# A change to a kernel

A Trainium2 kernel in raw Bass. Each change is traced through the code before it is run; then its result is given, and at the end why.

## The inputs

From the reference program:

~~~python
kernel_name = 'mk_gnn_resnorm_d4_gnn_r8_589de8'
~~~

The reference program's inputs, by name, type and shape:

~~~text
x: float32 [6250, 128]
src: int32 [206250]
dst: int32 [206250]
edge_weight: float32 [206250]
edge_weight1: float32 [206250, 1]
L0_gnn_query_kernel: float32 [128, 128]
L0_gnn_query_bias: float32 [128]
L0_gnn_key_kernel: float32 [128, 128]
L0_gnn_key_bias: float32 [128]
L0_gnn_kernel: float32 [128, 128]
L0_gnn_bias: float32 [128]
L1_gnn_theta_w: float32 [128, 128]
L1_gnn_phi_w: float32 [128, 128]
L1_gnn_fc1_w: float32 [128, 128]
L1_gnn_bn0_g: float32 [128]
L1_gnn_bn0_b: float32 [128]
L1_gnn_bn1_g: float32 [128]
L1_gnn_bn1_b: float32 [128]
L2_gnn_W: float32 [128, 128]
L2_gnn_b: float32 [128]
L2_gnn_gamma: float32 [128]
L2_gnn_beta: float32 [128]
L3_gnn_W1: float32 [128, 128]
L3_gnn_b1: float32 [128]
L3_gnn_W2: float32 [128, 128]
L3_gnn_b2: float32 [128]
~~~

## The kernel

This version passes the check below. Parts that the changes do not touch are left out, as marked.

~~~python
from contextlib import ExitStack
import concourse.bass as bass
from concourse import mybir
F32 = mybir.dt.float32
BF16 = mybir.dt.bfloat16
I32 = mybir.dt.int32
I16 = mybir.dt.int16
U32 = mybir.dt.uint32
U8 = mybir.dt.uint8
ALU = mybir.AluOpType
ACT = mybir.ActivationFunctionType
AX = mybir.AxisListType.X
P = 128
# ... lines 14 to 16 left out
G = 4
GE = G * P
# ... lines 19 to 26 left out
        self.NB1 = (self.NB + 2) // 2 * 2
# ... lines 28 to 43 left out
        self.eng, self.sem, self.n = eng, sem, 0
# ... lines 45 to 65 left out
    def sb(name, cols, dt=F32, parts=P):
        return ctx.enter_context(nc.sbuf_tensor(name, [parts, cols], dt))
    def ps(name, cols, dt=F32):
        return ctx.enter_context(nc.psum_tensor(name, [P, cols], dt))
    def sem(name, own=False):
        if own:
            return k["sems"].ctx.enter_context(nc.semaphore(name))
        taken.append(k["sems"].take(name))
        return taken[-1]
    ctx.push(lambda et, ev, tb: None if et else (k["sems"].hand_back(taken) if taken else None))
    return sb, ps, sem
def phase_constants(nc, s, x_in, k):
    with ExitStack() as ctx:
        sb, ps, sem = scope(nc, ctx, k)
# ... lines 80 to 84 left out
        with nc.Block() as block:
# ... lines 86 to 92 left out
            def _(dve):
# ... lines 94 to 99 left out
                c.go(nc.vector.tensor_copy(k["iota_2"][:, :], f2[:, :]))
# ... lines 101 to 109 left out
                c.go(nc.vector.tensor_scalar(k["before"][:, 3 * P:], ff[:, :], col, None, ALU.is_lt))
                c.step(nc.vector.tensor_scalar(k["after"][:, :], ff[:, :], col, None, ALU.is_gt))
# ... lines 112 to 123 left out
def phase_sort_input(nc, s, z, k, a, key_in, other_in, weight_in, tag):
    with ExitStack() as ctx:
        sb, ps, sem = scope(nc, ctx, k)
# ... lines 127 to 159 left out
        with nc.Block() as block:
# ... lines 161 to 188 left out
            def _(dve):
# ... lines 190 to 235 left out
                if not z.LT:
                    dve.wait_ge(nxt_in, 16)
                    c.step(nc.vector.tensor_tensor(nxt[:, :], nxt[:, :], kf[:, :], ALU.is_lt))
                    nc.vector.tensor_reduce(bad[:, :], nxt[:, :], AX, ALU.add).then_inc(bad_made, 1)
# ... lines 240 to 259 left out
def one_hot(nc, k, out, n, values, t0):
    return nc.vector.tensor_tensor(out[:, :].rearrange("p (v t) -> p v t", t=8),
                                   k["iota_8"][:, 0:8 * n].rearrange("p (v t) -> p v t", t=8),
                                   values[:, bass.ds(t0, 8)].unsqueeze(1).broadcast_to([P, n, 8]), ALU.is_equal)
def of_tile(t, j):
    return t[:, :].rearrange("p (v t) -> p v t", t=8)[:, :, j]
class Histogram:
    def __init__(self, nc, s, k, a, sb, ps, sem, tag):
# ... lines 268 to 271 left out
        self.made = [sem(f"onehot_made{u}") for u in range(2)]
# ... lines 273 to 277 left out
    def vector_half(self, dve, i, u):
# ... lines 279 to 281 left out
        one_hot(self.nc, self.k, self.hi1[u], self.s.NB1, self.a["hi"], t0).then_inc(self.made[u], 1)
# ... lines 283 to 289 left out
    def tensor_half(self, pe, i, u):
        pe.wait_ge(self.made[u], i)
# ... lines 292 to 297 left out
def phase_block_counts(nc, s, z, k, a, tag):
    NB1, W = s.NB1, 16 * s.NB1
    with ExitStack() as ctx:
        sb, ps, sem = scope(nc, ctx, k)
        R = range(2)
# ... lines 303 to 305 left out
        made, used = [sem(f"bc_made{u}") for u in R], [sem(f"bc_used{u}") for u in R]
        ready, done, out = sem("bc_ready"), sem("bc_done"), sem("bc_out")
        n = z.TT // 16
        iota = k["iota_8"][:, 0:8 * NB1].rearrange("p (v t) -> p v t", t=8).unsqueeze(1).broadcast_to([P, 2, NB1, 8])
        def hot(u, t0):
            return nc.vector.tensor_tensor(hi1[u][:, :].rearrange("p (m v t) -> p m v t", m=2, t=8), iota,
                                           a["hi"][:, bass.ds(t0, 16)].rearrange("p (m t) -> p m t", t=8).unsqueeze(2)
                                           .broadcast_to([P, 2, NB1, 8]), ALU.is_equal).then_inc(made[u], 1)
# ... lines 314 to 317 left out
        with nc.Block() as block:
            @block.vector
            def _(dve):
# ... lines 321 to 325 left out
                with dve.Fori(0, n // 2) as i:
                    for u in R:
                        dve.wait_ge(used[u], i + 1)
                        hot(u, (i * 2 + u) * 16)
                for u in range(n % 2):
                    dve.wait_ge(used[u], n // 2 + 1)
                    hot(u, (n - 1) * 16)
                dve.wait_ge(done, 1)
                nc.vector.tensor_reduce(a["in_block"][:, :], tot[:, :].rearrange("p (b t) -> p b t", t=8), AX, ALU.add).then_inc(out, 1)
# ... lines 335 to 337 left out
            def _(pe):
                pe.wait_ge(ready, 2)
                nc.tensor.matmul(tot[:, :], zero_b[:, 0:P], zero_b[:, :], start=True, stop=False)
                with pe.Fori(0, n // 2) as i:
                    for u in R:
                        pe.wait_ge(made[u], i + 1)
                        add(u)
                for u in range(n % 2):
                    pe.wait_ge(made[u], n // 2 + 1)
# ... lines 347 to 374 left out
def phase_offsets(nc, s, z, k, a, L, tag):
    with ExitStack() as ctx:
        sb, ps, sem = scope(nc, ctx, k)
        NB1 = s.NB1
# ... lines 379 to 390 left out
        with nc.Block() as block:
# ... lines 392 to 402 left out
                nc.tensor.matmul(p1[:, NB1:2 * NB1], k["after"][:, :], a["counts"][:, :], start=True, stop=True).then_inc(sums, 1)
# ... lines 404 to 409 left out
            def _(dve):
# ... lines 411 to 431 left out
                if not z.LT:
# ... lines 433 to 445 left out
                    for n, (b0, b1) in enumerate(block_shares(s)):
                        c.step(nc.vector.tensor_reduce(m[:, n:n + 1], run[:, b0:b1], AX, ALU.add))
# ... lines 448 to 450 left out
                for q in range(z.GC):
                    c.step(nc.vector.tensor_scalar(m[:, 0:s.NB], gend[:, 0:s.NB], gid[:, q:q + 1], None, ALU.is_le))
                    c.step(nc.vector.tensor_reduce(gb[:, q:q + 1], m[:, 0:s.NB], AX, ALU.add))
# ... lines 454 to 459 left out
def phase_positions(nc, s, z, k, a, tag, counted=None):
    with ExitStack() as ctx:
        sb, ps, sem = scope(nc, ctx, k)
        tally = Histogram(nc, s, k, counted, sb, ps, sem, tag + "c") if counted else None
        NB1 = s.NB1
# ... lines 465 to 470 left out
        sel, base = [sb(f"sel{h}" + tag, 4 * NB1) for h in range(2)], [sb(f"base{h}" + tag, 4) for h in range(2)]
# ... lines 472 to 479 left out
        S = {n: [sem(f"{n}{h}") for h in lots] for n in ("krow_in", "oh_turned", "oh_copied", "looked", "counted", "summed", "pos_ready", "ranked")}
        made = [sem(f"q_made{u}") for u in range(2)]
# ... lines 482 to 488 left out
        with nc.Block() as block:
            @block.sync
            def _(sp):
                with if_needed(sp), sp.Fori(1, n + 2) as i:
                    for h in lots:
                        sp.wait_ge(S["ranked"][h], i)
# ... lines 495 to 497 left out
            def _(dve):
                def build(i, u):
                    t0 = (i - 1) * 16 + u * 8
                    for h in (2 * u, 2 * u + 1):
                        dve.wait_ge(S["looked"][h], i)
                    one_hot(nc, k, lo1[u], P, a["lo"], t0)
                    one_hot(nc, k, hi1[u], NB1, a["hi"], t0).then_inc(made[u], 1)
                    for h in (2 * u, 2 * u + 1):
                        dve.wait_ge(S["krow_in"][h], i * 16)
                        for j in range(4):
                            t = t0 + (h % 2) * 4 + j
                            last = nc.vector.scalar_tensor_tensor(
                                out=same[h][:, j * 4 * P:(j * 4 + j + 1) * P], in0=krow[h][:, 0:(j + 1) * P],
                                scalar=a["key"][:, bass.ds(t, 1)], in1=k["before"][:, (3 - j) * P:],
                                op0=ALU.is_equal, op1=ALU.mult, accum_out=rank[h][:, j:j + 1])
                        last.then_inc(S["ranked"][h], 1)
                def select(i, h):
# ... lines 515 to 519 left out
                    nc.vector.tensor_tensor(sel[v][:, :].rearrange("p (j b) -> p j b", j=4), look[v][:, :].rearrange("p (j b) -> p j b", j=4),
                                            hi1[h // 2][:, :].rearrange("p (b t) -> p t b", t=8)[:, v * 4:v * 4 + 4, :], ALU.mult
                                            ).then_inc(S["summed"][h], 1)
                def total(i, h):
                    v = h % 2
                    dve.wait_ge(S["summed"][h], i * 3 - 2)
                    nc.vector.tensor_reduce(base[v][:, :], sel[v][:, :].rearrange("p (j b) -> p j b", j=4), AX, ALU.add
                                            ).then_inc(S["summed"][h], 1)
                def add_rank(i, h):
                    v = h % 2
                    dve.wait_ge(S["summed"][h], i * 3 - 1)
                    dve.wait_ge(S["ranked"][h], i + 1)
# ... lines 532 to 538 left out
                with if_needed(dve):
                    for h in lots:
                        dve.sem_inc(S["ranked"][h], 1)
# ... lines 542 to 544 left out
                    build(1, 0)
                    build(1, 1)
                    if counted:
                        tally.vector_start(dve)
                    with dve.Fori(1, n + 1) as i:
                        for u in range(2):
# ... lines 551 to 554 left out
                            total(i, h0)
                            select(i, h1)
                            add_rank(i, h0)
                            total(i, h1)
# ... lines 559 to 561 left out
                            build(i + 1, u)
# ... lines 563 to 582 left out
            def _(pe):
                with if_needed(pe):
                    if counted:
                        tally.tensor_start()
                    with pe.Fori(1, n + 1) as i:
                        for h in lots:
                            u, v = h // 2, h % 2
                            pe.wait_ge(made[u], i)
# ... lines 591 to 620 left out
def phase_lists(nc, s, z, k, a, L, tag):
    with ExitStack() as ctx:
        sb, ps, sem = scope(nc, ctx, k)
# ... lines 624 to 629 left out
        with nc.Block() as block:
# ... lines 631 to 673 left out
            def _(dve):
# ... lines 675 to 678 left out
                c.step(nc.vector.tensor_tensor(pgj(L["place"]), r4[:, :, :, 0], base[:, :].unsqueeze(2).broadcast_to([P, z.NGS, G]),
# ... lines 680 to 695 left out
    def sb(name, cols, dt=F32, parts=P):
        return ctx.enter_context(nc.sbuf_tensor(name + tag, [parts, cols], dt))
# ... lines 698 to 707 left out
def pair_hot(nc, out, iota, n, values, pairs):
    return nc.vector.tensor_tensor(out.rearrange("p (q v t) -> p q v t", q=pairs, t=2),
                                   iota[:, 0:2 * n].rearrange("p (v t) -> p v t", t=2).unsqueeze(1).broadcast_to([P, pairs, n, 2]),
                                   values.rearrange("p (q t) -> p q t", t=2).unsqueeze(2).broadcast_to([P, pairs, n, 2]), ALU.is_equal)
def of_pair(out, n, j):
    return out.rearrange("p (q v t) -> p q v t", v=n, t=2)[:, j // 2, :, j % 2]
# ... lines 714 to 723 left out
        def sb(name, cols, dt=F32, parts=P):
            return ctx.enter_context(nc.sbuf_tensor(name, [parts, cols], dt))
# ... lines 726 to 751 left out
    return ((rounds_of(eng, L, z) + 1) >> 1).with_bounds(min_val=1, max_val=z.NGS // (2 * U))
def phase_bucket_ranks(nc, s, z, k, a, L, B, T):
    C = z.NGS * G
    NB1, FQ, R = s.NB1, FIELDS, 4
    with ExitStack() as ctx:
        sb, ps, sem = scope(nc, ctx, k)
        si, hi_i, lo_i = sb("bk_si", C, I32), sb("bk_hi", C, I32), sb("bk_lo", C, I32)
        sh, pre, eq = sb("bk_sh", C + 32, BF16), sb("bk_pre", C), sb("bk_eq", C)
# ... lines 760 to 775 stand in the diff
        def gq(t, q):
            return t[:, 0:C].rearrange("p (g q t) -> p g q t", q=2, t=2)[:, :, q, :]
        with nc.Block() as block:
            @block.vector
            def _(dve):
                c = Chain(dve, step)
                n = double_rounds(dve, L, z)
                c.step(nc.vector.tensor_copy(si[:, :], L["gather"][:, 0:C]))
                c.go(nc.vector.tensor_single_scalar(hi_i[:, :], si[:, :], 7, ALU.arith_shift_right))
                c.step(nc.vector.tensor_single_scalar(lo_i[:, :], si[:, :], P - 1, ALU.bitwise_and))
                c.go(nc.vector.tensor_copy(sh[:, 0:C], hi_i[:, :]))
                c.go(nc.vector.memset(sh[:, C:], 0.0))
                c.go(nc.vector.memset(same[:, 0:1], 0.0))
                c.go(nc.vector.tensor_tensor(same[:, 1:], a["gblock"][:, 1:], a["gblock"][:, 0:z.NGS - 1], ALU.is_equal))
                c.go(nc.vector.tensor_copy(after_b[:, :], k["after"][:, :]))
                c.go(nc.vector.tensor_copy(ones_b[:, :], k["ones"][:, :]))
                c.go(nc.vector.memset(crow[0][:, :], 0.0))
# ... lines 793 to 800 stand in the diff
                    dve.wait_ge(counted[u % 2], 4 * i + u // 2 * 2 + 2)
                    for g in range(2):
                        if g == 0:
                            prev = ro[(u - 1) % R][:, 3 * NB1:4 * NB1]
                        else:
                            prev = ro[u][:, NB1:2 * NB1]
                            dve.wait_ge(folded[u], 2 * i + 1)
                        nc.vector.scalar_tensor_tensor(
                            out=ro[u][:, g * 2 * NB1:(g + 1) * 2 * NB1].rearrange("p (c b) -> p c b", c=2),
# ... lines 810 to 828 stand in the diff
                    c.step(nc.vector.tensor_tensor(gj(eq)[:, :, d:], gj(sh)[:, :, d:], gj(sh)[:, :, 0:G - d], ALU.is_equal))
                    c.step(nc.vector.tensor_tensor(gj(pre)[:, :, d:], gj(pre)[:, :, d:], gj(eq)[:, :, d:], ALU.add))
                for q in range(2):
                    c.go(nc.vector.tensor_scalar(f5[:, :, q, 0, :], gq(lo_i, q), 1.0, None, ALU.add))
                    c.go(nc.vector.tensor_scalar(f5[:, :, q, 1, :], gq(L["place"], q), 1.0, None, ALU.add))
                    c.step(nc.vector.tensor_copy(f5[:, :, q, 2, :], gq(L["weight"], q)))
                    c.step(nc.vector.tensor_tensor(gq(rest, q), gq(L["weight"], q), f5[:, :, q, 2, :], ALU.subtract))
                    c.step(nc.vector.tensor_copy(f5[:, :, q, 3, :], gq(rest, q)))
# ... lines 837 to 854 stand in the diff
                c.step(nc.vector.tensor_single_scalar(lo_i[:, :], si[:, :], P - 1, ALU.bitwise_and))
                c.go(nc.vector.tensor_copy(T["slot"][:, 0:C], lo_i[:, :]))
                c.go(nc.vector.tensor_copy(rest[:, :], hi_i[:, :]))
                dve.wait_ge(step, c.n)
                c.step(nc.vector.scalar_tensor_tensor(out=T["key"][:, 0:C], in0=rest[:, :], scalar=64.0, in1=sh[:, 0:C],
                                                      op0=ALU.mult, op1=ALU.add))
            @block.tensor
            def _(pe):
# ... lines 863 to 875 stand in the diff
                eng.sem_inc(counted[e], 8)
                eng.wait_ge(cleared, 2)
                with eng.Fori(1, n + 1) as i:
                    for u in range(e, R, 2):
                        bs = [eng.value_load(L["block"][0:1, bass.ds((i - 1) * 8 + u * 2 + g, 1)], min_val=0, max_val=s.NB) for g in range(2)]
                        eng.wait_ge(folded[u], 2 * i + 2)
                        for g in range(2):
                            eng.wait_ge(counted[e], 4 * i + 4 + u // 2 * 2 + g)
                            eng.sem_inc(count_go[e], 1)
                            copy(crow[e][:, bass.ds(bs[g] * NB1, NB1)], ro[u][0:1, (2 * g + 1) * NB1:(2 * g + 2) * NB1]).then_inc(counted[e], 1)
# ... lines 886 to 897 left out
def phase_bucket_tables(nc, s, z, k, a, L, B, T, kept):
    NB1, OV, XC = s.NB1, B.OV, B.XC
    F = 1 + OV
    with ExitStack() as ctx:
        sb, ps, sem = scope(nc, ctx, k)
# ... lines 903 to 919 left out
        def by_db(t):
            return t[:, :].unsqueeze(1).broadcast_to([P, XC, NB1])
        def x3(t):
            return t[:, :].rearrange("p (c b) -> p c b", b=NB1)
        with nc.Block() as block:
# ... lines 925 to 929 left out
            def _(dve):
# ... lines 931 to 939 left out
                c.step(nc.vector.tensor_reduce(q1[:, :], ov[:, :], AX, ALU.max))
                c.step(nc.vector.tensor_scalar(keep[:, :], few[:, :], -1.0, 1.0, ALU.mult, ALU.add))
                c.step(nc.vector.tensor_tensor(vals[:, 0:1], q1[:, :], keep[:, :], ALU.mult))
                for q in range(OV):
                    v = vals[:, 1 + q:2 + q]
                    c.step(nc.vector.tensor_scalar(m[:, :], inc[:, :], float(q), None, ALU.is_le))
                    c.step(nc.vector.tensor_reduce(blk[:, q:q + 1], m[:, :], AX, ALU.add))
                    c.step(nc.vector.tensor_tensor(m[:, :], m[:, :], inc[:, :], ALU.mult))
                    c.step(nc.vector.tensor_reduce(q1[:, :], m[:, :], AX, ALU.max))
# ... lines 949 to 953 left out
                ident = k["ident"][0:NB1, 0:NB1].unsqueeze(2)
                d3 = dg[:, :].rearrange("p (b f) -> p b f", f=F + OV)
                c.step(nc.vector.tensor_tensor(d3[:, :, 0:F], ident.broadcast_to([NB1, NB1, F]),
                                               vals[:, :].unsqueeze(1).broadcast_to([NB1, NB1, F]), ALU.mult))
                nc.vector.tensor_tensor(d3[:, :, F:], ident.broadcast_to([NB1, NB1, OV]),
                                        blk[:, :].unsqueeze(1).broadcast_to([NB1, NB1, OV]), ALU.mult).then_inc(dg_made, 1)
# ... lines 960 to 992 left out
                by_x = idx[:, :].unsqueeze(2).broadcast_to([P, XC, NB1])
# ... lines 994 to 1002 left out
                for t, v in zip(got, (k["iota_f"], xst, L["gcount"], adj, spans)):
                    c.step(nc.vector.tensor_tensor(x3(e2), x3(e1), v[:, 0:NB1].unsqueeze(1).broadcast_to([P, XC, NB1]), ALU.mult))
                    c.step(nc.vector.tensor_reduce(t[:, :], x3(e2), AX, ALU.add))
# ... lines 1006 to 1039 left out
def phase_bucket_fill(nc, s, z, k, L, B, T):
    NT, OV, FQ = B.AT, B.OV, FIELDS
    with ExitStack() as ctx:
        sb, ps, sem = scope(nc, ctx, k)
# ... lines 1044 to 1062 left out
        with nc.Block() as block:
            @block.vector
            def _(dve):
# ... lines 1066 to 1070 left out
                with dve.Fori(0, nw) as w:
# ... lines 1072 to 1077 left out
                    with dve.Fori(g0, g1) as g:
# ... lines 1079 to 1082 left out
                        nc.vector.tensor_tensor(here.rearrange("p (q v t) -> p q v t", q=2, t=2),
                                                cur[:, :].unsqueeze(1).unsqueeze(3).broadcast_to([P, 2, NT, 2]),
                                                T["key"][:, bass.ds(g * G, G)].rearrange("p (q t) -> p q t", t=2).unsqueeze(2)
                                                .broadcast_to([P, 2, NT, 2]), ALU.is_equal).then_inc(tile_made, 1)
                        pair_hot(nc, put[:, bass.ds(half * (G * P), G * P)], k["iota_2"], P, T["slot"][:, bass.ds(g * G, G)], 2)
                        dve.wait_ge(tile_made, c + 1)
                        nc.vector.tensor_tensor(spread_[:, bass.ds(half * SP_, SP_)].rearrange("p (x v t) -> p x v t", v=NT, t=2),
                                                here.rearrange("p (q y) -> p q y", q=2).unsqueeze(2).broadcast_to([P, 2, FQ, NT * 2]),
                                                T["fields"][:, bass.ds(g * FQ * G, FQ * G)].rearrange("p (x t) -> p x t", t=2)
                                                .unsqueeze(2).broadcast_to([P, 2 * FQ, NT, 2]), ALU.mult).then_inc(spread_made, 1)
            @block.tensor
            def _(pe):
# ... lines 1095 to 1097 left out
                with pe.Fori(0, nw) as w:
# ... lines 1099 to 1101 left out
                    with pe.Fori(g0, g1) as g:
# ... lines 1103 to 1105 left out
                        for t in range(G):
                            last = nc.tensor.matmul(
                                acc[:, :], of_pair(put[:, bass.ds(half * (G * P), G * P)], P, t),
                                of_pair(spread_[:, bass.ds(half * SP_, SP_)], FQ * NT, t), start=False, stop=False)
# ... lines 1110 to 1166 left out
def pair_one_hot(nc, k, out, lst, at, pairs):
    return nc.vector.tensor_tensor(
        out[:, :].rearrange("p (e q v t) -> p e q v t", e=2, q=2, t=2)[:, :, 0:pairs],
        k["iota1_2"][:, :].rearrange("p (v t) -> p v t", t=2).unsqueeze(1).unsqueeze(1).broadcast_to([P, 2, pairs, P, 2]),
        lst[:, bass.ds(at, 8)].rearrange("p (e q t) -> p e q t", e=2, t=2)[:, :, 0:pairs].unsqueeze(3).broadcast_to([P, 2, pairs, P, 2]),
        ALU.is_equal)
def phase_spmm(nc, s, k, B, table, width, acc, weighted, tag):
    NQ, AT, OV, FG = B.NQ, B.AT, B.OV, FIELDS * G
    R = Ring(NQ, 4)
    with ExitStack() as ctx:
        sb, ps, sem = scope(nc, ctx, k)
        lst = sb("sp_lst" + tag, 2 * B.cols, BF16)
        oh = [sb(f"sp_oh{r}" + tag, 8 * P, BF16) for r in range(R.size)]
        ohw = [sb(f"sp_ohw{r}" + tag, 3 * G * P, BF16) for r in range(R.size)] if weighted else None
        adj = [sb(f"sp_adj{r}" + tag, G * P, F32 if weighted else BF16) for r in range(R.size)]
        over, total = sb("sp_over" + tag, OV * width, F32 if weighted else BF16), sb("sp_total" + tag, width)
# ... lines 1183 to 1190 left out
        with nc.Block() as block:
# ... lines 1192 to 1195 left out
            def _(dve):
# ... lines 1197 to 1199 left out
                with dve.Fori(0, nw) as w:
                    at = (w & 1) * B.cols
                    dve.wait_ge(lists_ready, w + 1)
                    def pair(q):
                        r = R.slot(q)
                        dve.wait_ge(adj_made[r], R.before(w, q) + 1)
                        pair_one_hot(nc, k, oh[r], lst, at + q * FG, B.held(q) // 2).then_inc(paired[r] if weighted else oh_made[r], 1)
                    def weigh(q):
# ... lines 1208 to 1210 left out
                        return nc.vector.tensor_tensor(
                            ohw[r][:, 0:n * 6 * P].rearrange("p (x v t) -> p x v t", v=P, t=2),
                            oh[r][:, G * P:(G + 2 * n) * P].rearrange("p (q y) -> p q y", q=n).unsqueeze(2).broadcast_to([P, n, 3, 2 * P]),
                            lst[:, bass.ds(at + q * FG + 8, 6 * n)].rearrange("p (x t) -> p x t", t=2).unsqueeze(2).broadcast_to([P, 3 * n, P, 2]),
# ... lines 1215 to 1224 left out
            def _(pe):
# ... lines 1226 to 1229 left out
                with pe.Fori(0, nw) as w:
                    for q in range(NQ + 1):
                        if q < NQ:
# ... lines 1233 to 1235 left out
                            for t in range(B.held(q)):
                                part = aps[r][:, t * P:(t + 1) * P]
                                at_src = of_pair(oh[r][:, :], P, t)
# ... lines 1239 to 1242 left out
                                else:
                                    last = nc.tensor.matmul(part, at_src, of_pair(oh[r][:, :], P, G + t), start=True, stop=True)
# ... lines 1245 to 1260 left out
            def _(act):
# ... lines 1262 to 1264 left out
                with act.Fori(0, nw) as w:
# ... lines 1266 to 1273 left out
                    nc.scalar.copy(total[:, :], out[:, :]).then_inc(gathered, 1)
            @block.gpsimd
            def _(pool):
# ... lines 1277 to 1286 left out
                with pool.Fori(0, nw) as w:
# ... lines 1288 to 1292 left out
                    for c in range(width // D):
                        nc.gpsimd.tensor_tensor(acc[:, bass.ds(b * D, D)], acc[:, bass.ds(b * D, D)], total[:, c * D:(c + 1) * D], ALU.add
# ... lines 1295 to 1300 left out
def load_piece(B, eng, w, n, buf, landed, rows=None):
# ... lines 1302 to 1304 left out
    src = rows[bass.ds(w, 1), :] if not isinstance(w, int) else rows[w:w + 1, :]
# ... lines 1306 to 1313 left out
def phase_bucket_sort(nc, s, k, B):
    NT, AT, NQ, FQ, RC = B.NT, B.AT, B.NQ, FIELDS, B.raw_cols
    R, LAG, AHEAD = Ring(NQ, 3, True), 2, 3
    p0 = 2
    assert R.uses[R.slot(NQ - 1)] == 1
    with ExitStack() as ctx:
        sb, ps, sem = scope(nc, ctx, k)
# ... lines 1321 to 1325 left out
        oh = [sb(f"bs_oh{r}", GE, BF16) for r in range(R.size)]
# ... lines 1327 to 1337 left out
        l_made, ranked, rk_set, oh_made, placed = ([sem(f"bs_{x}{r}") for r in range(R.size)] for x in
                                                           ("l_made", "ranked", "rk_set", "oh_made", "placed"))
        last_q = NQ - 1
        fields = sps[:, :].rearrange("p (q j f) -> p f q j", j=G, f=FQ)
        with nc.Block() as block:
# ... lines 1343 to 1377 left out
            def _(pe):
                nw = B.windows(pe, s)
                for r in range(R.size):
                    pe.sem_inc(l_made[r], 1)
                    pe.sem_inc(ranked[r], 1)
# ... lines 1383 to 1387 left out
                def rank(w, q):
# ... lines 1389 to 1393 left out
                    last.then_inc(ranked[r], 1)
                for q in range(AHEAD):
                    rank(0, q)
                with pe.Fori(0, nw) as w:
                    half = (w & 1) * RC
                    pe.wait_ge(raw_in, w * 16 + 16)
                    for q in range(NQ):
# ... lines 1401 to 1405 left out
                        for j in range(B.held(q)):
                            t = q * G + j
                            last = nc.tensor.matmul(sps[:, t * FQ:(t + 1) * FQ], of_pair(oh[r][:, :], P, j), at[:, t, :], start=True, stop=True)
# ... lines 1409 to 1418 left out
            def _(act):
                nw = B.windows(act, s)
                def keep_rank(w, q):
                    r = R.slot(q)
                    act.wait_ge(ranked[r], R.before(w, q) + 2)
# ... lines 1424 to 1450 left out
            def _(dve):
# ... lines 1452 to 1465 left out
                def own_keys(w):
                    half, at = (w & 1) * RC, (w & 1) * KW
                    dve.wait_ge(raw_in, w * 16 + 16)
                    nc.vector.tensor_scalar(key[:, bass.ds(at, KW)].rearrange("p (t d) -> p t d", d=2),
                                            lin[:, bass.ds(half, AT)].unsqueeze(2).broadcast_to([P, AT, 2]),
# ... lines 1471 to 1473 left out
                def compare(w, q):
                    r, n = R.slot(q), B.held(q)
                    dve.wait_ge(ranked[r], R.before(w, q) + 1)
                    nc.vector.tensor_tensor(lt[r][:, 0:n * P].rearrange("p (j e d) -> p j e d", j=n, d=2),
                                            krow[:, bass.ds((w & 1) * (AT * P) + q * GE, n * P)].rearrange("p (j e d) -> p j e d", j=n, d=2),
                                            key[:, bass.ds((w & 1) * KW + q * G * 2, n * 2)].rearrange("p (j d) -> p j d", d=2).unsqueeze(2)
                                            .broadcast_to([P, n, P // 2, 2]), ALU.is_gt).then_inc(l_made[r], 1)
                def hot(w, q):
                    r = R.slot(q)
                    dve.wait_ge(rk_set[r], R.before(w, q) + 2)
                    dve.wait_ge(placed[r], R.before(w, q) + (p0 if q == last_q else 1))
                    pair_hot(nc, oh[r][:, 0:B.held(q) * P], k["iota_2"], P, rk[r][:, 0:B.held(q)], B.held(q) // 2).then_inc(oh_made[r], 1)
                def step_ahead(w, q):
# ... lines 1487 to 1492 left out
                    hot(w, q)
# ... lines 1494 to 1514 left out
        sb, ps, sem = scope(nc, ctx, k)
# ... lines 1516 to 1523 left out
    F, R = weights.shape[1], 3
    with ExitStack() as ctx:
        sb, ps, sem = scope(nc, ctx, k)
# ... lines 1527 to 1571 left out
def phase_parts(nc, s, k, src, rest, parts, pairs=()):
    with ExitStack() as ctx:
        sb, ps, sem = scope(nc, ctx, k)
        step, stored = sem("parts_step"), sem("parts_stored")
        made, less = ([sem(f"parts_{x}{u}") for u in range(2)] for x in ("made", "less"))
        p4 = parts[:, :].rearrange("p (b c f) -> p b c f", c=3, f=D)
        at = [slice(0, s.NB1 // 2), slice(s.NB1 // 2, s.NB1)]
        def cast(copy, u, c):
            return copy(p4[:, at[u], c, :], blocks(rest if c else src)[:, at[u], :]).then_inc(made[u], 1)
        with nc.Block() as block:
# ... lines 1582 to 1586 left out
            def _(dve):
                def lessen(u, c):
                    dve.wait_ge(made[u], c + 1)
# ... lines 1590 to 1598 left out
                for u in range(2):
                    dve.wait_ge(made[u], 3)
# ... lines 1601 to 1613 left out
        sb, ps, sem = scope(nc, ctx, k)
# ... lines 1615 to 1619 left out
def over_blocks(row, s):
    return row.unsqueeze(1).broadcast_to([P, s.NB1, row.shape[1]])
def blocks(t, f=D):
    return t[:, :].rearrange("p (b f) -> p b f", f=f)
def phase_layernorm(nc, s, k, y, tag):
    with ExitStack() as ctx:
        sb, ps, sem = scope(nc, ctx, k)
        sq, m, sd, rs = sb("ln_sq" + tag, s.NB1 * D), sb("ln_m" + tag, s.NB1), sb("ln_sd" + tag, s.NB1), sb("ln_rs" + tag, s.NB1)
        step, centred, squared, var_ready, sd_ready = sem("ln_step"), sem("ln_centred"), sem("ln_squared"), sem("ln_var"), sem("ln_sd")
        with nc.Block() as block:
            @block.vector
            def _(dve):
                c = Chain(dve, step)
                c.step(nc.vector.tensor_reduce(m[:, :], blocks(y), AX, ALU.add))
                c.step(nc.vector.tensor_scalar(m[:, :], m[:, :], 1.0 / D, None, ALU.mult))
                nc.vector.tensor_tensor(blocks(y), blocks(y), m[:, :].unsqueeze(2).broadcast_to([P, s.NB1, D]),
                                        ALU.subtract).then_inc(centred, 1)
                dve.wait_ge(squared, 1)
                c.step(nc.vector.tensor_reduce(m[:, :], blocks(sq), AX, ALU.add))
# ... lines 1639 to 1641 left out
                c.step(nc.vector.tensor_tensor(blocks(k["x"]), blocks(y), rs[:, :].unsqueeze(2).broadcast_to([P, s.NB1, D]), ALU.mult))
# ... lines 1643 to 1651 left out
def phase_self_scores(nc, s, k, qf, kf, own, most):
    with ExitStack() as ctx:
        sb, ps, sem = scope(nc, ctx, k)
# ... lines 1655 to 1657 left out
        with nc.Block() as block:
            @block.vector
            def _(dve):
                c = Chain(dve, step)
                for b in range(0, s.NB1, W):
                    n = min(W, s.NB1 - b)
                    c.step(nc.vector.tensor_tensor(prod[:, 0:n * D], qf[:, b * D:(b + n) * D], kf[:, b * D:(b + n) * D], ALU.mult))
                    c.step(nc.vector.tensor_reduce(own[:, b * H:(b + n) * H], prod[:, 0:n * D].rearrange("p (m d) -> p m d", d=HD), AX, ALU.add))
                c.step(nc.vector.tensor_copy(most[:, :], own[:, :]))
def phase_scores(nc, s, k, B, QP, KP):
    NQ, NT, OV, TW = B.NQ, B.NT, B.OV, 3 * D
# ... lines 1669 to 1672 left out
    with ExitStack() as ctx:
        sb, ps, sem = scope(nc, ctx, k)
# ... lines 1675 to 1693 left out
        with nc.Block() as block:
# ... lines 1695 to 1735 left out
            def _(dve):
# ... lines 1737 to 1768 left out
                with dve.Fori(0, nw) as w:
                    half = (w & 1) * (NT * H)
                    dve.wait_ge(att_stored, w * 32 + 32)
                    for q in range(NQ):
# ... lines 1773 to 1781 left out
                        nc.vector.tensor_reduce(att[:, bass.ds(half, NT * H)].rearrange("p (j q h) -> p q j h", j=G, h=H)[:, q, 0:n],
                                                prod[x][:, 0:n * D].rearrange("p (j h d) -> p j h d", j=n, d=HD), AX, ALU.add).then_inc(summed[x], 1)
# ... lines 1784 to 1830 left out
def phase_maxima(nc, s, k, B, most):
    NQ, NT, OV = B.NQ, B.NT, B.OV
    W, HQ, S = NT * H, NQ * H, s.NB * H
    twos = [range(q, min(q + 2, NQ)) for q in range(0, NQ, 2)]
    last = len(twos) - 1
    R = Ring(len(twos), 3, True)
    r_last = R.slot(last)
    with ExitStack() as ctx:
        sb, ps, sem = scope(nc, ctx, k)
# ... lines 1840 to 1842 left out
        oh = [sb(f"x_oh{r}", 2 * GE, BF16) for r in range(R.size)]
# ... lines 1844 to 1851 left out
        with nc.Block() as block:
            @block.sync
            def _(sp):
# ... lines 1855 to 1860 left out
                def load(n, w):
# ... lines 1862 to 1865 left out
                    sp.dma_start(mask[:, bass.ds(half * GE, GE)],
                                 B.mask[bass.ds(w, 1), :].rearrange("o (q x) -> (o q) x", x=GE).unsqueeze(1).broadcast_to([NQ, H, GE])
# ... lines 1868 to 1881 left out
            def _(pe):
# ... lines 1883 to 1901 left out
                with pe.Fori(0, nw) as w:
# ... lines 1903 to 1905 left out
                    for d, sets in enumerate(twos):
                        r = R.slot(d)
                        pe.wait_ge(oh_made[r], R.before(w, d) + 1)
                        for q in sets:
                            for j in range(B.held(q)):
                                t = q * G + j
                                into = mps[:, t * H:(t + 1) * H] if t < s.NB else eps[:, (t - s.NB) * H:(t - s.NB + 1) * H]
                                for c in range(3):
                                    end = nc.tensor.matmul(into, of_pair(oh[r][:, :], P, t - sets[0] * G),
# ... lines 1915 to 1920 left out
            def _(dve):
# ... lines 1922 to 1945 left out
                def hot(w, d):
                    r, n, at = R.slot(d), sum(B.held(q) for q in twos[d]), twos[d][0] * G
                    if d == 0:
                        dve.wait_ge(ends_in, w * 16 + 16)
                    dve.wait_ge(used[r], R.before(w, d) + 1)
                    values = ends[:, at:at + n] if isinstance(w, int) else ends[:, bass.ds((w & 1) * NT + at, n)]
                    pair_hot(nc, oh[r][:, 0:n * P], k["iota1_2"], P, values, n // 2).then_inc(oh_made[r], 1)
# ... lines 1953 to 2020 left out
        sb, ps, sem = scope(nc, ctx, k)
# ... lines 2022 to 2044 left out
def phase_messages(nc, s, k, B, VP, mparts, acc):
    NQ, NT, OV, TW, M = B.NQ, B.NT, B.OV, 3 * D, D + H
# ... lines 2047 to 2051 left out
    with ExitStack() as ctx:
        sb, ps, sem = scope(nc, ctx, k)
# ... lines 2054 to 2056 left out
        oh, diff, msg, sums = ([sb(f"m_{x}{r}", n) for r in range(X.size)] for x, n in
# ... lines 2058 to 2070 left out
        with nc.Block() as block:
# ... lines 2072 to 2092 left out
            def _(dve):
# ... lines 2094 to 2113 left out
                with dve.Fori(0, B.windows(dve, s)) as w:
# ... lines 2115 to 2125 left out
                    for q in range(NQ):
# ... lines 2127 to 2132 left out
                        nc.vector.tensor_tensor(m4[:, :, 0:D].rearrange("p j (h d) -> p j h d", h=H),
                                                vps[x][:, 0:n * D].rearrange("p (j h d) -> p j h d", j=n, h=H),
                                                m4[:, :, D:].unsqueeze(3).broadcast_to([P, n, H, HD]), ALU.mult).then_inc(msg_made[x], 1)
# ... lines 2136 to 2144 left out
            def _(pe):
# ... lines 2146 to 2149 left out
                with pe.Fori(0, B.windows(pe, s)) as w:
# ... lines 2151 to 2164 left out
                    def values(q):
# ... lines 2166 to 2199 left out
            def _(act):
# ... lines 2201 to 2211 left out
                with act.Fori(0, B.windows(act, s)) as w:
# ... lines 2213 to 2218 left out
                    def cast(q):
# ... lines 2220 to 2222 left out
                        nc.scalar.copy(oh[x][:, 0:B.held(q) * P], ops[:, 0:B.held(q) * P]).then_inc(oh_made[x], 1)
# ... lines 2224 to 2271 left out
        sb, ps, sem = scope(nc, ctx, k)
# ... lines 2273 to 2290 left out
def phase_edge_tiles(nc, s, k, B, PP, RP, e_tiles, stats):
    NQ, NT, OV, TW = B.NQ, B.NT, B.OV, 3 * D
# ... lines 2293 to 2297 left out
        sb, ps, sem = scope(nc, ctx, k)
# ... lines 2299 to 2402 left out
def phase_fc_tiles(nc, s, k, B, fcT, sc, sh, e_tiles, stats, empty):
    NQ = B.NQ
    X, I = Ring(NQ, 4, True), Ring(NQ, 8)
    R = range(X.size)
    a0 = max(X.uses)
    with ExitStack() as ctx:
        sb, ps, sem = scope(nc, ctx, k)
# ... lines 2410 to 2414 left out
        with nc.Block() as block:
# ... lines 2416 to 2428 left out
            def _(act):
                nc.scalar.activation(r0[:, :], sh, ACT.Relu).then_inc(r0_made, 1)
                for u in R:
                    act.sem_inc(z_made[u], 1)
                with act.Fori(0, fast_windows(act, s, B)) as w:
                    for q in range(NQ):
# ... lines 2435 to 2439 left out
                        nc.scalar.activation(act_t[x][:, 0:m], ein[i][:, 0:m], ACT.Relu, bias=sh, scale=sc).then_inc(a_made[x], 1)
# ... lines 2441 to 2464 left out
def phase_out_tiles(nc, s, k, B, fcs, shrow, sc, sh, e_tiles, acc, counts):
    NQ, NT, FG = B.NQ, B.NT, FIELDS * G
    D1 = D + 1
    X = Ring(NQ, 4, True)
    R = range(X.size)
    last_q = NQ - 1
    with ExitStack() as ctx:
        sb, ps, sem = scope(nc, ctx, k)
        ein, act_t, zs, oh = ([sb(f"u_{x}{u}", GE) for u in R] for x in ("e", "a", "z", "oh"))
# ... lines 2474 to 2481 left out
        with nc.Block() as block:
# ... lines 2483 to 2502 left out
            def _(act):
# ... lines 2504 to 2506 left out
                def normalise(w, q):
# ... lines 2508 to 2511 left out
                    nc.scalar.activation(act_t[x][:, 0:m], ein[x][:, 0:m], ACT.Relu, bias=sh, scale=sc).then_inc(a_made[x], 1)
# ... lines 2513 to 2590 left out
def phase_edge_sums(nc, s, z, k, L, PP, table, e_dram, stats, kept):
    with ExitStack() as ctx:
        sb, ps, sem = scope(nc, ctx, k)
        R = range(U)
        row = [sb(f"e_row{u}", G * D) for u in R]
        oh = [sb(f"e_oh{u}", G * P, BF16) for u in R]
# ... lines 2597 to 2602 left out
        S = {n: [sem(f"e_{n}{u}") for u in R] for n in
             ("idx_set", "oh_made", "oh_turned", "oh_copied", "e_made", "e_copied", "e_free", "stored", "stat")}
# ... lines 2605 to 2689 left out
        sb, ps, sem = scope(nc, ctx, k)
# ... lines 2691 to 2729 left out
def phase_fc_stats(nc, s, z, k, L, fcT, sc, sh, e_dram, stats):
    with ExitStack() as ctx:
        sb, ps, sem = scope(nc, ctx, k)
        R = range(U)
# ... lines 2734 to 2736 left out
        S = {n: [sem(f"f_{n}{u}") for u in R] for n in ("e_in", "a_made", "z_made", "stat")}
        with nc.Block() as block:
# ... lines 2739 to 2748 left out
            def _(act):
# ... lines 2750 to 2752 left out
                with act.Fori(1, n + 1) as i:
                    for u in R:
                        act.wait_ge(S["e_in"][u], i * 16)
                        act.wait_ge(S["z_made"][u], i)
                        nc.scalar.activation(act_t[u][:, :], ein[u][:, :], ACT.Relu, bias=sh, scale=sc).then_inc(S["a_made"][u], 1)
# ... lines 2758 to 2774 left out
def phase_fc_weights(nc, s, k, fc, sc, sh, fcs, shrow):
    with ExitStack() as ctx:
        sb, ps, sem = scope(nc, ctx, k)
        t, dg = sb("w_t", D), sb("w_dg", D)
        p1, p2 = ps("w_p1", D), ps("w_p2", D)
        step, made, done = sem("w_step"), sem("w_made"), sem("w_done")
        with nc.Block() as block:
            @block.vector
            def _(dve):
                c = Chain(dve, step)
                nc.vector.tensor_scalar(t[:, :], fc[:, :], sc, None, ALU.mult).then_inc(made, 1)
                nc.vector.tensor_scalar(dg[:, :], k["ident"][:, :], sh, None, ALU.mult).then_inc(made, 1)
# ... lines 2787 to 2792 left out
            def _(pe):
                pe.wait_ge(made, 2)
                nc.tensor.transpose(p1[:, :], t[:, :], k["ident"][:, :]).then_inc(done, 1)
                nc.tensor.matmul(p2[:, :], k["ones"][:, :], dg[:, :], start=True, stop=True).then_inc(done, 1)
def phase_edge_out(nc, s, z, k, L, fcs, shrow, sc, sh, e_dram, acc, counts, kept):
    D1 = D + 1
    with ExitStack() as ctx:
        sb, ps, sem = scope(nc, ctx, k)
        R = range(U)
# ... lines 2802 to 2805 left out
        oh = [sb(f"o_oh{u}", G * P) for u in R]
# ... lines 2807 to 2809 left out
        S = {n: [sem(f"o_{n}{u}") for u in R] for n in ("e_in", "a_made", "z_made", "z_shifted", "z_relu", "oh_made", "summed", "copied")}
        chain, add_go, loaded = sem("o_chain"), sem("o_add_go"), sem("o_loaded")
        place = sb("o_place", z.NGS * G)
        with nc.Block() as block:
# ... lines 2814 to 2824 left out
            def _(act):
# ... lines 2826 to 2828 left out
                def normalise(i):
                    for u in R:
                        act.wait_ge(S["e_in"][u], i * 16)
                        act.wait_ge(S["z_made"][u], i)
                        nc.scalar.activation(act_t[u][:, :], ein[u][:, :], ACT.Relu, bias=sh, scale=sc).then_inc(S["a_made"][u], 1)
# ... lines 2834 to 2911 left out
        sb, ps, sem = scope(nc, ctx, k)
# ... lines 2913 to 2927 left out
        sb, ps, sem = scope(nc, ctx, k)
# ... lines 2929 to 2944 left out
        sb, ps, sem = scope(nc, ctx, k)
# ... lines 2946 to 2997 left out
        sb, ps, sem = scope(nc, ctx, k)
# ... lines 2999 to 3004 left out
def phase_turn(nc, k, pairs, tag):
    with ExitStack() as ctx:
        sb, ps, sem = scope(nc, ctx, k)
        tp = ps("t_tp" + tag, len(pairs) * P)
        diff = [sb(f"t_diff{n}" + tag, P) for n in range(len(pairs))]
        made, turned, out = sem("t_made"), sem("t_turned"), sem("t_out")
        with nc.Block() as block:
            @block.vector
            def _(dve):
                for n, (dst, src, minus) in enumerate(pairs):
                    if minus is None:
                        nc.vector.tensor_copy(diff[n][:, :], src[:, :]).then_inc(made, 1)
                    else:
                        nc.vector.tensor_tensor(diff[n][:, :], src[:, :], minus[:, :], ALU.subtract).then_inc(made, 1)
# ... lines 3019 to 3023 left out
            def _(pe):
                pe.wait_ge(made, len(pairs))
# ... lines 3026 to 3028 left out
def gnn_kernel(nc, x, src, dst, edge_weight, q_w, q_b, k_w, k_b, v_w, att_bias, theta, phi, fc1, g0, b0, g1, b1,
# ... lines 3030 to 3039 left out
    with ExitStack() as top:
# ... lines 3041 to 3058 left out
        L.update(slow=tile(top, "slow_rounds", 1, I32, 1), paths=tile(top, "paths", 2))
        kept = (dram("kept_place", [P, zd.NGS * G]), nc.dram_tensor("kept_gather", [P, (zd.NGS + U) * G], U32).ap())
        with ExitStack() as c0:
            C = zd.NGS * G
# ... lines 3063 to 3151 left out
        sb, ps, sem = scope(nc, ctx, k)
# ... lines 3153 to 3160 left out
        sb, ps, sem = scope(nc, ctx, k)
# ... lines 3162 to 3193 left out
~~~

## The check

Each version is built for the chip and then run in the instruction-level simulator with its race detector on. The run must end, and the outputs must be finite and agree with the reference within bounds. A version can fail by a data race, a semaphore race, a deadlock, NaN or inf, wrong values, a read of memory that it has not written, or a refusal by the build. The simulator fills memory that was never written with NaN and refuses most reads of bytes that still belong to an earlier tile.

## Change 1, to the kernel above

~~~diff
--- before.py
+++ after.py
@@ -760,16 +760,20 @@
         rr, rest = sb("bk_rr", C), sb("bk_rest", C)
         same = sb("bk_same", z.NGS)
         after_b, ones_b = sb("bk_after", P, BF16), sb("bk_ones", P, BF16)
-        oh = [sb(f"bk_oh{u}", 8 * NB1, BF16) for u in range(R)]
-        ro = [sb(f"bk_ro{u}", 4 * NB1) for u in range(R)]
-        sel = [sb(f"bk_sel{u}", 8 * NB1) for u in range(2)]
+        V = R // 2
+        oh2 = [sb(f"bk_oh{v}", 16 * NB1, BF16) for v in range(V)]
+        ro2 = [sb(f"bk_ro{v}", 8 * NB1) for v in range(V)]
+        oh = [oh2[u // 2][:, u % 2 * 8 * NB1:(u % 2 + 1) * 8 * NB1] for u in range(R)]
+        ro = [ro2[u // 2][:, u % 2 * 4 * NB1:(u % 2 + 1) * 4 * NB1] for u in range(R)]
+        sel = [sb(f"bk_sel{v}", 16 * NB1) for v in range(V)]
         crow = [sb(f"bk_crow{e}", NB1 * NB1, F32, 1) for e in range(2)]
         rt = [ps(f"bk_rt{u}", 4 * NB1) for u in range(R)]
         step, cleared, cnt_in = sem("bk_step"), sem("bk_cleared"), sem("bk_cnt_in")
-        made, ranked, folded = ([sem(f"bk_{n}{u}") for u in range(R)] for n in ("made", "ranked", "folded"))
+        made = [sem(f"bk_made{v}") for v in range(V)]
+        ranked, folded = ([sem(f"bk_{n}{u}") for u in range(R)] for n in ("ranked", "folded"))
         counted, count_go = [sem(f"bk_counted{e}") for e in range(2)], [sem(f"bk_count_go{e}") for e in range(2)]
         merged = sem("bk_merged")
-        chosen = [sem(f"bk_chosen{u}") for u in range(2)]
+        chosen = [sem(f"bk_chosen{v}") for v in range(V)]
         f5 = T["fields"][:, :].rearrange("p (g q f t) -> p g q f t", q=2, f=FQ, t=2)
         def gj(t):
             return t[:, 0:C].rearrange("p (g j) -> p g j", j=G)
@@ -793,8 +797,6 @@
                 c.go(nc.vector.memset(crow[1][:, :], 0.0))
                 c.step(nc.vector.memset(ro[R - 1][:, :], 0.0))
                 dve.sem_inc(cleared, 2)
-                def build(i, u):
-                    pair_hot(nc, oh[u % R][:, :], k["iota_2"], NB1, sh[:, bass.ds((i - 1) * 16 + u * 8, 8)], 4).then_inc(made[u % R], 1)
                 def fold(i, u):
                     g0 = (i - 1) * 8 + u * 2
                     dve.wait_ge(ranked[u], i)
@@ -810,19 +812,24 @@
                             in0=prev.unsqueeze(1).broadcast_to([P, 2, NB1]), scalar=same[:, bass.ds(g0 + g, 1)],
                             in1=rt[u][:, g * 2 * NB1:(g + 1) * 2 * NB1].rearrange("p (c b) -> p c b", c=2),
                             op0=ALU.mult, op1=ALU.add).then_inc(folded[u], 1)
-                def choose(i, u):
-                    dve.wait_ge(folded[u], 2 * i + 2)
+                def choose(i, v):
+                    for u in (2 * v, 2 * v + 1):
+                        dve.wait_ge(folded[u], 2 * i + 2)
                     nc.vector.tensor_tensor(
-                        sel[u % 2][:, :].rearrange("p (g t b) -> p g t b", g=2, t=G),
-                        ro[u][:, :].rearrange("p (g c b) -> p g c b", g=2, c=2)[:, :, 0, :].unsqueeze(2).broadcast_to([P, 2, G, NB1]),
-                        oh[u][:, :].rearrange("p (q b t) -> p q t b", q=4, t=2), ALU.mult).then_inc(chosen[u % 2], 1)
-                def total(i, u):
-                    dve.wait_ge(chosen[u % 2], 4 * i - 3 + 2 * (u // 2))
-                    nc.vector.tensor_reduce(rr[:, bass.ds((i - 1) * 32 + u * 8, 8)], sel[u % 2][:, :].rearrange("p (t b) -> p t b", b=NB1),
-                                            AX, ALU.add).then_inc(chosen[u % 2], 1)
+                        sel[v][:, :].rearrange("p (g t b) -> p g t b", g=4, t=G),
+                        ro2[v][:, :].rearrange("p (g c b) -> p g c b", g=4, c=2)[:, :, 0, :].unsqueeze(2).broadcast_to([P, 4, G, NB1]),
+                        oh2[v][:, :].rearrange("p (q b t) -> p q t b", q=8, t=2), ALU.mult).then_inc(chosen[v], 1)
+                def total(i, v):
+                    dve.wait_ge(chosen[v], 2 * i - 1)
+                    nc.vector.tensor_reduce(rr[:, bass.ds((i - 1) * 32 + v * 16, 16)], sel[v][:, :].rearrange("p (t b) -> p t b", b=NB1),
+                                            AX, ALU.add).then_inc(chosen[v], 1)
+                def hot(i, v):
+                    values = sh[:, v * 16:v * 16 + 16] if isinstance(i, int) else sh[:, bass.ds((i - 1) * 32 + v * 16, 16)]
+                    pair_hot(nc, oh2[v][:, :], k["iota_2"], NB1, values, 8).then_inc(made[v], 1)
                 for u in range(R):
                     dve.sem_inc(folded[u], 2)
-                    pair_hot(nc, oh[u][:, :], k["iota_2"], NB1, sh[:, u * 8:u * 8 + 8], 4).then_inc(made[u], 1)
+                for v in range(V):
+                    hot(1, v)
                 c.go(nc.vector.memset(rr[:, :], 0.0))
                 c.go(nc.vector.memset(pre[:, :], 0.0))
                 for d in range(1, G):
@@ -837,18 +844,19 @@
                     c.step(nc.vector.tensor_tensor(gq(rest, q), gq(rest, q), f5[:, :, q, 3, :], ALU.subtract))
                     c.step(nc.vector.tensor_copy(f5[:, :, q, 4, :], gq(rest, q)))
                 with dve.Fori(1, n + 1) as i:
-                    for u in range(R):
-                        fold(i, u)
-                        if u > 0:
-                            total(i, u - 1)
-                            pair_hot(nc, oh[u - 1][:, :], k["iota_2"], NB1, sh[:, bass.ds(i * 32 + (u - 1) * 8, 8)], 4).then_inc(made[u - 1], 1)
-                        choose(i, u)
-                    total(i, R - 1)
-                    pair_hot(nc, oh[R - 1][:, :], k["iota_2"], NB1, sh[:, bass.ds(i * 32 + (R - 1) * 8, 8)], 4).then_inc(made[R - 1], 1)
+                    for v in range(V):
+                        fold(i, 2 * v)
+                        fold(i, 2 * v + 1)
+                        if v:
+                            total(i, v - 1)
+                            hot(i + 1, v - 1)
+                        choose(i, v)
+                    total(i, V - 1)
+                    hot(i + 1, V - 1)
                 for e in range(2):
                     dve.wait_ge(counted[e], 4 * n + 8)
                 nc.vector.tensor_tensor(crow[0][:, :], crow[0][:, :], crow[1][:, :], ALU.max).then_inc(merged, 1)
-                dve.wait_ge(chosen[1], n * 4)
+                dve.wait_ge(chosen[V - 1], n * 2)
                 c.step(nc.vector.tensor_tensor(rr[:, :], rr[:, :], pre[:, :], ALU.add))
                 c.step(nc.vector.tensor_copy(si[:, :], rr[:, :]))
                 c.go(nc.vector.tensor_single_scalar(hi_i[:, :], si[:, :], 7, ALU.arith_shift_right))
@@ -863,13 +871,14 @@
                 n = double_rounds(pe, L, z)
                 with pe.Fori(1, n + 1) as i:
                     for u in range(R):
-                        pe.wait_ge(made[u], i)
+                        if u % 2 == 0:
+                            pe.wait_ge(made[u // 2], i)
                         pe.wait_ge(folded[u], 2 * i)
                         for g in range(2):
                             for c, w in enumerate((after_b, ones_b)):
                                 for j in range(G):
                                     last = nc.tensor.matmul(rt[u][:, (2 * g + c) * NB1:(2 * g + c + 1) * NB1], w[:, :],
-                                                            of_pair(oh[u][:, :], NB1, g * G + j), start=(j == 0), stop=(j == G - 1))
+                                                            of_pair(oh[u], NB1, g * G + j), start=(j == 0), stop=(j == G - 1))
                         last.then_inc(ranked[u], 1)
             def keep_counts(eng, copy, e):
                 n = double_rounds(eng, L, z)
~~~

### Trace

1. Hunks in order.
   - Allocations: `oh`, `ro` become column slices of paired `oh2[v]` (16·NB1 BF16) and `ro2[v]` (8·NB1), V = 2. `sel` becomes 16·NB1 wide. `made` and `chosen` go per v.
   - `build` is removed.
   - `choose` and `total` work on a pair v. `hot` is new. The prologue builds two wide one-hots.
   - DVE loop: now `fold(i, 2v)`, `fold(i, 2v+1)`, then the previous pair's `total` and `hot`, then `choose(i, v)`. The tail waits on `chosen[V - 1]`.
   - PE: `made[u // 2]` is waited on only for even u, and `of_pair(oh[u], ...)` takes the slice directly.

2. Slices and space. `oh[1]` is columns 8·NB1 to 16·NB1 of `oh2[0]`, and `ro[3]` is columns 4·NB1 to 8·NB1 of `ro2[1]`. In `oh2[v]` rearranged with q=8, pairs q=0..3 belong to u=2v and q=4..7 to u=2v+1, each 2·NB1 wide, so the halves match what `of_pair(oh[u], NB1, g*G+j)` addresses. In `ro2[v]`, g=0,1 are the first half and g=2,3 the second; c=0 takes the offset rows of each group. The only growth is `sel`: 64·NB1 bytes more per partition. Later `ro[u][0:1, ...]` reads still index a two-dimensional access pattern. Closed.

3. One-hot columns. `hot(1, v)` reads `sh` columns 0..15 and 16..31. In the loop `hot(i + 1, v)` reads from i·32 + v·16; for i = n the end is 32n + 32. The bound min `NGS // (2 * U)` in `double_rounds`, with eight groups per trip as the `L["block"]` index shows, gives 32n ≤ C, and `sh` holds C + 32 columns with the tail zeroed. Same extent as the removed reads. Closed.

4. Can `hot(i+1, v)` overwrite `oh2[v]` while PE reads it? Before it on DVE come `fold(i, 2v)` and `fold(i, 2v+1)`, each with `dve.wait_ge(ranked[u], i)`; `ranked` rises on the last matmul of each u. The DVE reader `choose(i, v)` is finished because `total(i, v)` waits `chosen[v]` ≥ 2i-1. PE reads after `made[v]` ≥ i: value 1 from the prologue, then one per trip. For u odd the even u's wait already covered both halves. Closed.

5. Counts of `chosen[v]`: `choose` and `total` each add one per trip. Trip 1: choose gives 1, total waits 1, gives 2. Trip 2: choose gives 3, total waits 3. Trip n ends at 2n, which the tail `dve.wait_ge(chosen[V - 1], n * 2)` matches. The `rr` columns (i-1)·32 + v·16, width 16, tile the round exactly. Closed.

6. `folded[u]`: starts at 2 by `sem_inc`, two increments per trip, so after trip i it holds 2i + 2. `choose(i, v)` waits for that on both u. PE's `pe.wait_ge(folded[u], 2 * i)` therefore sees the previous trip's fold having drained `rt[u]`. The copying engines wait 2i+2 too. Closed.

7. The fold chain across u. The fold of u starts with `prev = ro[(u - 1) % R][:, 3 * NB1:4 * NB1]` for g=0, which is the output of fold(i, u-1) at g=1 (columns 2·NB1 to 4·NB1). The full body of `fold` before that read is: `dve.wait_ge(ranked[u], i)`, then `dve.wait_ge(counted[u % 2], 4 * i + u // 2 * 2 + 2)`. The only `folded` wait inside is on `folded[u]`, 2i+1, and only for g=1. What orders the read of `ro[u-1]` behind its write?
   - Old order: `fold(i, u)`, then `choose(i, u)`, whose `dve.wait_ge(folded[u], 2 * i + 2)` stood before `fold(i, u+1)`. That wait closed the dependence.
   - New order, trip 1, v=0: fold(1,0) g=0, wait `folded[0]` ≥ 3, fold(1,0) g=1 issues and will raise `folded[0]` to 4; then fold(1,1) waits `ranked[1]` ≥ 1 and `counted[1]` ≥ 6, and g=0 reads `ro[0][:, 3*NB1:]`. No wait for `folded[0]` ≥ 4 stands between.

8. Can the other two waits imply it?
   - `ranked[1]` ≥ 1 comes from PE after `made[0]` ≥ 1 and `folded[1]` ≥ 2, all satisfied in the prologue; PE does not wait for this trip's `folded[0]` before u=1.
   - `counted[1]` starts at 8, so 6 is met at once. For a middle trip i=2 it asks 4·2+2 = 10, the two copies of u=1 in trip 1; they depend on trip 1's folds, not on trip 2's `folded[0]`.
   - Engine e=1 handles only u=1,3, so it never waits on `folded[0]` itself.

   Nothing covers the write.

9. Does the DVE queue itself cover it? The Trainium skill's VectorE page says the drain does not make a same-engine read after write safe, and that consecutive dependent instructions without a semaphore read stale tails of a tile. Here the bytes read are the tail of the previous output, and the two instructions are adjacent on DVE. The kernel itself places `dve.wait_ge(folded[u], 2 * i + 1)` between g=0 and g=1 for the same kind of dependence. This suspicion stays open on every trip, for u=1 and u=3.

10. Even u: fold(i,2) reads `ro[1]` after `choose(i,0)` waited `folded[1]` ≥ 2i+2. fold(i+1,0) reads `ro[3]` after `choose(i,1)`. For i=1, u=0 reads the memset of `ro[R - 1]` closed by `c.step` and later steps. These are ordered.

11. Other effects: `sel[v]` rewritten by `choose(i+1, v)` follows its reader `total(i, v)`, with many waits between; `total(i, v)` is followed by folds and `choose` of the other pair. No deadlock: PE needs only the prior trip's folds, and the copiers run from `folded`. The build sees no new kind of operand.

12. Weighing: step 7 is a read after write on DVE with the covering wait moved to after the second fold, present in every schedule from the first trip. Values may or may not be wrong, but the race detector meets the unordered pair first. The forecast is a data race on `ro2[0]` between fold(1,0) g=1 and fold(1,1) g=0.

Verdict before the run: it fails with a data race (chance of passing: 5 in 100).

### Result

The version failed with a data race.

~~~text
RaceCondition: Single-core race (core 0)
READ(bk_ro0) without proper synchronization with prior op WRITE(bk_ro0) which is DVE instruction #257, but this READ is only synchronized with DVE instructions through #256.
Prior Instruction I-1857 : DVE TensorScalarPtr out=[dt.float32@bk_ro0_set+100:[[400, 128], [1, 100]]] in=[dt.float32@bk_ro0_set+50:[[400, 128], [0, 2], [1, 50]], dt.float32@bk_same_set:R[DVE_tmp_1862][[456, 128], [1, 1]], dt.float32@bk_rt0_set+100:[[200, 128], [1, 100]]] op0=AluOpType.mult reverse0=False op1=AluOpType.add reverse1=False apply_transpose=False is_tensor_scalar_addr=False is_scalar_tensor_tensor=True is_tensor_tensor_scan=False negate_second_output=False  update:S[pos_ready3]++1
Current Instruction I-1866 : DVE TensorScalarPtr out=[dt.float32@bk_ro0_set+200:[[400, 128], [1, 100]]] in=[dt.float32@bk_ro0_set+150:[[400, 128], [0, 2], [1, 50]], dt.float32@bk_same_set:R[DVE_tmp_1871][[456, 128], [1, 1]], dt.float32@bk_rt1_set:[[200, 128], [1, 100]]] op0=AluOpType.mult reverse0=False op1=AluOpType.add reverse1=False apply_transpose=False is_tensor_scalar_addr=False is_scalar_tensor_tensor=True is_tensor_tensor_scan=False negate_second_output=False  update:S[pos_ready2]++1
~~~

## Trying a fix

Step 7 found it: the prior write I-1857, DVE #257, is `fold(1, 0)` at g=1; the read I-1866 of `bk_ro0` from +150 is `fold(1, 1)` at g=0, ordered only through #256. The repair here waits on `folded[u - 1]` before every odd fold, u=3 included.

~~~diff
--- before.py
+++ after.py
@@ -805,4 +805,6 @@
                         if g == 0:
                             prev = ro[(u - 1) % R][:, 3 * NB1:4 * NB1]
+                            if u % 2:
+                                dve.wait_ge(folded[u - 1], 2 * i + 2)
                         else:
                             prev = ro[u][:, NB1:2 * NB1]
~~~

`folded[u - 1]` starts at 2 and gains two per trip, so 2i + 2 is reached exactly when the even fold's g=1 write ends. Its next increment comes a trip later on the same engine, so no miscount or deadlock follows. Even folds stay covered by `choose`. The patch adds no memory. The remaining risk is a second fault in the paired `choose`, `total` or `hot` that the first race hid; their counts and orders hold when recounted. Chance of passing: 92 in 100.

The patched version passed the check.

The run confirms that a wait for the even fold's last increment removes the reported race and that the check finds no second fault behind it; the patched version was not run on a chip. The patch cures the fault and keeps the paired tables and wide instructions. The same wait could equally stand at the head of `fold`, before its wait on `ranked[u]`.

## Why change 1 failed

The rule: a DVE instruction that reads what an earlier DVE instruction wrote needs between them an explicit drain of DVE, or a wait that shows the write has ended, on that write's own increment or on one that comes after it. The code applies it, as a wait, between the halves of one fold, and the Trainium skill's VectorE page states that the drain emitted after every DVE op does not make such a read safe. Before the change, `choose(i, u)` stood between the folds, and its `dve.wait_ge(folded[u], 2 * i + 2)` gave that order.

On a chip the read can be stale: the page measured stale tails between consecutive DVE instructions, and no DVE compute instruction stands between these two. Not run there.

The trace in hindsight. The forecast was right. Steps 7 and 8 decided it and hold: the first found the missing wait, and the second closed the two waits that might have stood in for it. The pair that step 12 named, on `ro2[0]`, is the reported one. Step 3 misnames `NGS // (2 * U)` as a min, where the printed line gives it as `max_val`; the value of `U` is not printed, but the conclusion stands because the removed reads reached the same last column. Step 11 says that PE needs only the prior trip's folds, but PE also waits for `made[v]` to reach i; that increment comes from the prologue or the prior trip's `hot`, so its conclusion of no deadlock stands. The message settles step 9's doubt, whether queue order on DVE alone would satisfy the checker: it does not. Step 10's remark on the memset of `ro[R - 1]` rests on `Chain`, whose lines are left out.

To carry over. When per-item steps on one engine are regrouped in pairs, look up which wait between two items ordered a carried value, and check that a wait which shows that write to have ended still stands before the next item's read.
